# A change to a kernel

A Trainium2 kernel in raw Bass. Each change is traced through the code before it is run; then its result is given, and at the end why.

## The inputs

From the reference program:

~~~python
kernel_name = 'mk_flamingo_gated_d4_seqx_r4_0b0c73'
~~~

The reference program's inputs, by name, type and shape:

~~~text
x: float32 [2, 512, 512]
ctx_2048: float32 [2, 1024, 512]
mask_BxS2_ff1: float32 [2, 1024]
mask_BxS2_ik0: int32 [2, 1024]
g_xattn: float32 [4]
g_ffn: float32 [4]
L0_xattn_Wq: float32 [512, 512]
L0_xattn_bq: float32 [512]
L0_xattn_Wk: float32 [512, 512]
L0_xattn_bk: float32 [512]
L0_xattn_Wv: float32 [512, 512]
L0_xattn_bv: float32 [512]
L0_xattn_Wqf: float32 [64, 32]
L0_xattn_Wkf: float32 [64, 32]
L0_xattn_Wo: float32 [512, 512]
L0_xattn_bo: float32 [512]
L0_ffn_W_up: float32 [2048, 512]
L0_ffn_W_gate: float32 [2048, 512]
L0_ffn_W_down: float32 [512, 2048]
L1_xattn_Wq: float32 [512, 512]
L1_xattn_bq: float32 [512]
L1_xattn_Wk: float32 [512, 512]
L1_xattn_bk: float32 [512]
L1_xattn_Wv: float32 [512, 512]
L1_xattn_bv: float32 [512]
L1_xattn_Wo: float32 [512, 512]
L1_xattn_bo: float32 [512]
L1_xattn_ln_gamma: float32 [512]
L1_xattn_ln_beta: float32 [512]
L1_xattn_residual_scale: float32 []
L1_ffn_Wq: float32 [512, 512]
L1_ffn_keys: float32 [4, 128, 2, 64]
L1_ffn_e_down: float32 [4096, 512]
L1_ffn_e_up: float32 [4096, 512]
L2_xattn_wq: float32 [512, 512]
L2_xattn_bq: float32 [512]
L2_xattn_wkv: float32 [1024, 512]
L2_xattn_bkv: float32 [1024]
L2_xattn_wp: float32 [512, 512]
L2_xattn_bp: float32 [512]
L2_ffn_w_gate: float32 [512, 8]
L2_ffn_wi_0: float32 [8, 512, 256]
L2_ffn_wi_1: float32 [8, 512, 256]
L2_ffn_wo: float32 [8, 256, 512]
L3_xattn_Wq: float32 [512, 512]
L3_xattn_bq: float32 [512]
L3_xattn_Wk: float32 [512, 512]
L3_xattn_bk: float32 [512]
L3_xattn_Wv: float32 [512, 512]
L3_xattn_bv: float32 [512]
L3_xattn_Wo: float32 [512, 512]
L3_xattn_bo: float32 [512]
L3_ffn_gate_w: float32 [8, 512]
L3_ffn_shared_gate_w: float32 [1, 512]
L3_ffn_shared_gate_up_w: float32 [2816, 512]
L3_ffn_shared_down_w: float32 [512, 1408]
L3_ffn_w13: float32 [8, 704, 512]
L3_ffn_w2: float32 [8, 512, 352]
~~~

## The kernel

This version passes the check below. Parts that the changes do not touch are left out, as marked.

~~~python
import math
from contextlib import ExitStack, contextmanager
import concourse.bass as bass
from concourse import mybir
F32 = mybir.dt.float32
F32R = mybir.dt.float32r
U32 = mybir.dt.uint32
I32 = mybir.dt.int32
ALU = mybir.AluOpType
ACT = mybir.ActivationFunctionType
AX_X = mybir.AxisListType.X
P = 128
D = 512
DC = D // P
BATCH = 2
SEQ = 512
CTX = 1024
TOK = BATCH * SEQ
TILES = TOK // P
HALF = 512
HALVES = TOK // HALF
EPS_LN = 1e-5
EPS_TERNARY = 1e-8
NK = 128
PEER_HEADS = 4
KEY_ROWS = 32
# ... lines 27 to 32 stand in the diff
        self.prefix = ""
    def sem(self, name):
        return self.nc.alloc_semaphore(name=f"{self.prefix}_{name}")
def setup_block(env):
    nc, io = env.nc, env.io
    env.prefix = "setup"
    x_loaded, gates_loaded = env.sem("x_loaded"), env.sem("gates_loaded")
    zeroed, made, tanh_done = env.sem("zeroed"), env.sem("made"), env.sem("tanh_done")
    iota_done = env.sem("iota_done")
    iota = env.stack.enter_context(nc.sbuf_tensor("iota", [P, 8], I32))
    with nc.Block() as block:
        @block.sync
        def _(sp):
            sp.dma_start(env.x[:], io["x"].rearrange("b (t p) d -> p (b t) d", p=P)).then_inc(x_loaded, 16)
            sp.dma_start(env.gates[:, 0:4], io["g_xattn"].partition_broadcast(P)).then_inc(gates_loaded, 16)
            sp.dma_start(env.gates[:, 4:8], io["g_ffn"].partition_broadcast(P)).then_inc(gates_loaded, 16)
            sp.wait_ge(x_loaded, 16)
        @block.gpsimd
        def _(pool):
# ... lines 52 to 57 left out
            nc.gpsimd.affine_select(out=env.ident[:], in_=env.ident[:], compare_op=ALU.not_equal, fill=1.0,
                                    base=0, pattern=[[-1, P]], channel_multiplier=1).then_inc(made, 1)
# ... lines 60 to 65 left out
def store_block(env, out):
    nc = env.nc
    env.prefix = "store"
    stored = env.sem("stored")
# ... lines 70 to 78 left out
        self.taken = False
    def begin(self, env):
        self.stats_done, self.var_done = env.sem("tile_stats_done"), env.sem("tile_var_done")
        self.taken = True
# ... lines 83 to 88 left out
def norm_block(env, name, split=None, quantised=False, load_context=None, rows=None, early_loads=None, router=None):
    nc = env.nc
    env.prefix = f"{name}_norm"
    stats_done, var_done, sd_done = env.sem("stats_done"), env.sem("var_done"), env.sem("sd_done")
    rstd_done, xn_done, transposed = env.sem("rstd_done"), env.sem("xn_done"), env.sem("transposed")
    taken, env.tile_stats.taken = env.tile_stats.taken, False
    meanvar = env.tile_stats.meanvar
    copied, high_done, low_done = env.sem("copied"), env.sem("high_done"), env.sem("low_done")
    with ExitStack() as local:
# ... lines 98 to 102 left out
        top = local.enter_context(nc.sbuf_tensor(f"{name}_norm_top", [P, 2, 2], F32))
# ... lines 104 to 121 left out
                def link(ins):
                    count[0] += 1
                    ins.then_inc(links, 1)
                    dve.wait_ge(links, count[0])
# ... lines 126 to 187 left out
def ternary_scales(env, name, partial, scale, half, neg_half, gate, weight):
    nc, io = env.nc, env.io
    env.prefix = f"{name}_scales"
    G, E = io["w1"].shape[0], io["w1"].shape[2] // DC
# ... lines 192 to 217 left out
def ffn_block(env, name, chunks, weight, x_parts, ternary=None, peer=None, meanwhile=None, guest=None, last_loads=None, final=True):
    nc, io = env.nc, env.io
    env.prefix = name
    w1, w2, w3 = io["w1"], io.get("w2"), io["w3"]
    G, E = w1.shape[0], w1.shape[2] // DC
# ... lines 223 to 236 left out
        env.prefix = f"{name}_final"
        env.tile_stats.begin(env)
        env.prefix = name
    assert G % 2 == 0 or RAW == 1
    after = [range(k * TILES // STEPS, (k + 1) * TILES // STEPS) for k in range(STEPS)]
# ... lines 242 to 246 left out
    y_done = env.sem("y_done")
# ... lines 248 to 252 left out
        sums_done, added = env.sem("sums_done"), env.sem("added")
        kept_done, ended = env.sem("kept_done"), env.sem("ended")
    with ExitStack() as local:
        def sb(n, shape, dt=F32):
            return local.enter_context(nc.sbuf_tensor(f"{name}_{n}", shape, dt))
# ... lines 258 to 275 left out
            sums = sb("sums", [P, PEER_HEADS, E])
# ... lines 277 to 288 left out
        def routes_tile(dve, g, s, t):
            row = routes[s][:, t, :]
# ... lines 291 to 297 left out
            def add(h):
# ... lines 299 to 335 left out
        y_ps = local.enter_context(nc.psum_tensor(f"{name}_y", [P, YB, D], F32))
        def terms(a, b):
            return [(m, n) for m in range(len(a)) for n in range(len(b)) if m + n < 2]
        with nc.Block() as block:
# ... lines 340 to 490 left out
            def _(dve):
                def hidden_step(g, s, k):
                    if k < STEPS:
# ... lines 494 to 499 left out
                        nc.vector.tensor_tensor(out, silu_sb[0:m, b, :], hidden_ps[0:m, b, 1, :], ALU.mult).then_inc(
                            product_done, 1)
                    if SPLIT_DOWN and k:
                        c, h, b = (k - 1) // HALVES, (k - 1) % HALVES, (k - 1) % PAIRS
                        m, cols = chunks[c], slice(h * HALF, (h + 1) * HALF)
                        dve.wait_ge(high_done, g * STEPS + k)
# ... lines 506 to 512 stand in the diff
                                                   ALU.mult, ALU.add).then_inc(y_used, 1)
                def quantise_up(g, s, side):
# ... lines 515 to 572 left out
class Slots:
    def __init__(self, env, name, local, N):
        nc = env.nc
# ... lines 576 to 584 stand in the diff
        self.up_loaded = [env.sem(f"up_loaded{e}") for e in range(EXPERTS)]
        self.down_loaded = [env.sem(f"down_loaded{e}") for e in range(EXPERTS)]
    def load_router(self, env, sp):
        sp.dma_start(self.router[:], env.io["router"]).then_inc(self.router_loaded, 16)
    def scatter(self, env, pool):
        pool.wait_ge(self.placed, 1)
# ... lines 591 to 597 stand in the diff
    env.prefix = f"{name}_experts"
    EX, I = EXPERTS, SLOT_TILES + 1
    N = EX + (1 if shared else 0)
    rows_copied, logits_done, step, exp_done = env.sem("rows_copied"), env.sem("logits_done"), env.sem("step"), env.sem("exp_done")
    chosen, ranked, counting, ones_made = env.sem("chosen"), env.sem("ranked"), env.sem("counting"), env.sem("ones_made")
    iota_made = env.sem("iota_made")
    with ExitStack() as local:
        def sb(n, shape, dt=F32):
            return local.enter_context(nc.sbuf_tensor(f"{name}_{n}", shape, dt))
        logits_T = sb("logits_T", [N, TOK])
        logits, top, index = sb("logits", [P, TILES, N]), sb("top", [P, TILES, 8]), sb("index", [P, TILES, 8], U32)
        index_f, less_max, exps = sb("index_f", [P, TILES, 8]), sb("less_max", [P, TILES, 9]), sb("exps", [P, TILES, 9])
        total, inv, pick = sb("total", [P, TILES, 2]), sb("inv", [P, TILES, 2]), sb("pick", [P, PICKS, TILES, EX])
        slot, at = sb("slot", [P, TILES, EX]), sb("at", [P, PICKS, TILES])
        chain, earlier = sb("chain", [P, 3, 4 + TILES, EX]), sb("earlier", [P, 1 + TILES, EX])
        both = chain[:, 0, 4:4 + TILES, :]
        ones, before = sb("ones", [P, P]), sb("before", [P, P])
# ... lines 615 to 621 stand in the diff
            @block.sync
            def _(sp):
                first["sync"](sp)
# ... lines 625 to 638 left out
            def _(pool):
                nc.gpsimd.memset(ones[:], 1.0).then_inc(ones_made, 1)
                pool.wait_ge(ones_made, 1)
                nc.gpsimd.affine_select(out=before[:], in_=ones[:], compare_op=ALU.is_gt, fill=0.0, base=0,
                                        pattern=[[1, P]], channel_multiplier=-1).then_inc(ones_made, 1)
# ... lines 644 to 649 stand in the diff
                for h in range(HALVES):
                    act.wait_ge(slots.logits_made, h + 1)
                    nc.scalar.copy(logits_T[:, h * HALF:(h + 1) * HALF], slots.logits_ps[0:N, h, :]).then_inc(rows_copied, 1)
                first["scalar"](act)
                act.wait_ge(step, 1)
                nc.scalar.activation(exps[:, :, 0:N], less_max[:, :, 0:N], ACT.Exp).then_inc(exp_done, 1)
            @block.vector
            def _(dve):
                links = env.sem("links")
                count = [0]
                def link(ins, wait=True):
                    count[0] += 1
                    ins.then_inc(links, 1)
                    if wait:
                        dve.wait_ge(links, count[0])
                def spread(ap, n=EX):
                    return ap.to_broadcast([P, TILES, n])
# ... lines 667 to 681 left out
                if shared:
                    link(nc.vector.tensor_scalar(less_max[:, :, EX:N], logits[:, :, EX:N], -1.0, None, ALU.mult), wait=False)
                link(nc.vector.tensor_copy(index_f[:], index[:]))
                dve.sem_inc(step, 1)
                for p in range(PICKS):
                    link(nc.vector.tensor_tensor(pick[:, p], spread(index_f[:, :, p:p + 1]), across(env.iota8[:]),
                                                 ALU.is_equal), wait=(p == PICKS - 1))
                link(nc.vector.tensor_tensor(both, pick[:, 0], pick[:, 1], ALU.add))
                dve.sem_inc(chosen, 1)
                for n in range(3):
                    to = earlier[:, 1:, :] if n == 2 else chain[:, n + 1, 4:, :]
                    link(nc.vector.tensor_tensor(to, chain[:, n, 4:, :], chain[:, n, 4 - 2 ** n:4 + TILES - 2 ** n, :], ALU.add))
                dve.sem_inc(chosen, 1)
                dve.wait_ge(exp_done, 1)
                link(nc.vector.tensor_reduce(total[:, :, 0], exps[:, :, 0:2 if normalise else EX], AX_X, ALU.add),
                     wait=not shared)
                if shared:
                    link(nc.vector.tensor_scalar(total[:, :, 1:2], exps[:, :, EX:N], 1.0, None, ALU.add))
                n = 2 if shared else 1
# ... lines 701 to 709 stand in the diff
                link(nc.vector.tensor_reduce(tiles_of[:], over[:], AX_X, ALU.add))
                link(nc.vector.tensor_scalar(tiles_of[:], tiles_of[:], 1.0, None, ALU.max))
                link(nc.vector.tensor_tensor(over[:], upto[:], tiles_of[:].unsqueeze(1).to_broadcast([P, EX, EX]), ALU.mult))
                link(nc.vector.tensor_reduce(end[:], over[:], AX_X, ALU.add))
                link(nc.vector.tensor_tensor(first_slot[:], end[:], tiles_of[:], ALU.subtract), wait=False)
                link(nc.vector.tensor_tensor(past[:], count_f[:].unsqueeze(2).to_broadcast([P, I, EX]),
                                             end[:].unsqueeze(1).to_broadcast([P, I, EX]), ALU.is_ge))
# ... lines 717 to 729 stand in the diff
    chunks = [min(P, E - c) for c in range(0, E, P)]
    NCH = len(chunks)
    I = SLOT_TILES
# ... lines 733 to 766 stand in the diff
                    pe.wait_ge(x_loaded[i % XS], 16 * (i // XS + 1))
                    if i >= 2:
                        pe.wait_ge(x_copied, i - 1)
                    for c in range(DC):
                        last = nc.tensor.transpose(x_ps[:, i % 2, c, :], xg[:, i % XS, c * P:(c + 1) * P], env.ident[:])
                    last.then_inc(x_turned, 1)
                def up(i, expert, side):
                    if side == 0:
                        if i < EXPERTS:
                            pe.wait_ge(slots.up_loaded[i], 16 * 2)
# ... lines 777 to 817 left out
            def _(act):
# ... lines 819 to 832 left out
                for i in range(I):
# ... lines 834 to 838 left out
                    nc.scalar.activation(silu[:, i % 2, :], gate_ps[:, i % 2, 0:E], ACT.Silu).then_inc(silu_done, 1)
                    if i:
                        copy_hidden(i - 1)
                copy_hidden(I - 1)
            @block.gpsimd
            def _(pool):
# ... lines 845 to 876 stand in the diff
                        dve.wait_ge(h_turned, i - 1)
                    nc.vector.tensor_tensor(hidden[:, i % 2, :], silu[:, i % 2, :], up_ps[:, i % 2, 0:E],
                                            ALU.mult).then_inc(hidden_done, 1)
# ... lines 880 to 898 stand in the diff
    env.prefix = f"{name}_keys"
    H = PEER_HEADS
# ... lines 901 to 905 left out
    with ExitStack() as local:
        def sb(n, shape, dt=F32):
            return local.enter_context(nc.sbuf_tensor(f"{name}_{n}", shape, dt))
# ... lines 909 to 911 left out
        past, pairs, top = sb("past", [P, H, 8]), sb("pairs", [P, 2, H, 8, 8]), sb("top", [P, H, 8])
# ... lines 913 to 915 left out
        with nc.Block() as block:
# ... lines 917 to 991 left out
            def _(dve):
                links = env.sem("links")
                count = [0]
                def link(ins, wait=True):
                    count[0] += 1
                    ins.then_inc(links, 1)
                    if wait:
                        dve.wait_ge(links, count[0])
                nc.vector.memset(keys[:], 0.0).then_inc(keys_clear, 1)
                link(nc.vector.memset(extra[:], 0.0))
                def best_keys(t):
                    u = t % 2
                    dve.wait_ge(sims_done, t + 1)
                    for f in range(H):
                        for side in range(2):
                            link(nc.vector.max(best[:, u, f, side, :], full[:, u, f, side * NK:(side + 1) * NK]),
                                 wait=(f == H - 1 and side == 1))
                    dve.sem_inc(best_done, 1)
                    for f in range(H):
                        link(nc.vector.max_index(index[:, u, f, :], best[:, u, f, 0, :], full[:, u, f, 0:NK]),
                             wait=(f == H - 1))
# ... lines 1013 to 1041 left out
class GroupWeights:
    def __init__(self, env, name, local):
        def sb(n, shape):
            return local.enter_context(env.nc.sbuf_tensor(f"{name}_{n}", shape, F32))
        env.prefix = f"{name}_weights"
# ... lines 1047 to 1054 left out
def streamed_attention_block(env, name, aT, weights, keep_mask=None, wo_dram=None, rows_of_output=()):
    nc, io = env.nc, env.io
    env.prefix = f"{name}_attn"
# ... lines 1058 to 1102 left out
    place = {item: j for j, item in enumerate(bank_order())}
# ... lines 1104 to 1106 left out
    folded, ones_made, stack_ones, summed = env.sem("folded"), env.sem("ones_made"), env.sem("stack_ones"), env.sem("summed")
# ... lines 1108 to 1110 left out
    norm_done, added, taken, inverted = env.sem("norm_done"), env.sem("added"), env.sem("taken"), env.sem("inverted")
    with ExitStack() as local:
        def sb(n, shape, dt=F32):
            return local.enter_context(nc.sbuf_tensor(f"{name}_{n}", shape, dt))
# ... lines 1115 to 1117 left out
        values, probs = sb("values", [P, V_SLOTS, KT, P]), sb("probs", [P, P_SLOTS, HG, SEQ])
# ... lines 1119 to 1122 left out
        ones, inv, total = sb("ones", [P, HD]), sb("inv", [P, SEQ]), sb("total", [P, HG, SEQ])
# ... lines 1124 to 1133 left out
        with nc.Block() as block:
# ... lines 1135 to 1328 left out
            def _(pool):
                def normalise(n):
# ... lines 1331 to 1429 left out
def token_major_block(env, name, aT, heads_out):
    nc = env.nc
    env.prefix = f"{name}_back"
    turned, copied = env.sem("turned"), env.sem("copied")
    with nc.psum_tensor(f"{name}_back_ps", [P, 4, DC, P], F32) as ps, nc.Block() as block:
# ... lines 1435 to 1448 left out
def linear_attention_block(env, name, heads_out, ternary, partial, rows, scratch, values_by):
    nc, io = env.nc, env.io
    env.prefix = f"{name}_attn"
    HEADS, HD, FD = 16, 32, 64
    FG, HG = 4, 4
    VC = HD + 1
    KT, QT = CTX // P, SEQ // P
    CT = BATCH * KT
# ... lines 1457 to 1473 left out
    with ExitStack() as local:
        def sb(n, shape, dt=F32):
            return local.enter_context(nc.sbuf_tensor(f"{name}_{n}", shape, dt))
        def psum(n):
            return local.enter_context(nc.psum_tensor(f"{name}_{n}", [P, 2, HALF], F32))
        ctxT, values = env.ctxT, sb("values", [P, CT, HEADS, VC])
# ... lines 1480 to 1482 left out
        kT, qT = sb("kT", [P, BATCH * CTX]), sb("qT", [P, TOK])
        kf, qf = sb("kf", [P, 2, HG * FD]), sb("qf", [P, MAPPED, SEQ])
        kv = sb("kv", [P, BATCH, 2, PAIR])
# ... lines 1486 to 1492 stand in the diff
            @block.sync
            def _(sp):
                def load_weights(f):
                    for to, of in ((wk, "wk"), (wq, "wq"), (bk, "bk"), (bq, "bq")):
                        sp.dma_start(to[:], io[of][bass.ds(f, 1)].rearrange("g p n -> p (g n)")).then_inc(w_loaded, 16)
                def load_abs(f):
                    for m, w in enumerate(ternary[:2]):
                        sp.dma_start(abs_in[:, m], w[bass.ds(f * 2, 2)].rearrange("g p n -> p g n")).then_inc(abs_loaded, 16)
                    sp.dma_start(abs_in[:, 2].rearrange("p g (r n) -> p (g r) n", n=D),
                                 ternary[2].rearrange("g (r p) n -> p (g r) n", p=P)[:, bass.ds(f * 4, 4), :]).then_inc(
                                     abs_loaded, 16)
                def load_rows(f):
                    for m in range(GUESTS):
                        sp.dma_start(rows_in[:, m, :], rows[m][bass.ds(f, 1)].rearrange("g p n -> p (g n)")).then_inc(
                            rows_loaded, 16)
                def store_rows(f):
                    sp.dma_start(scratch[0][bass.ds(f, 1)].rearrange("g p n -> p (g n)"), rows_T[:, 0, :]).then_inc(
                        rows_stored, 16)
                    sp.dma_start(scratch[1][:, :, bass.ds(f * P, P)],
                                 rows_T[:, 1, :].rearrange("p (c n) -> p c n", c=DC)).then_inc(rows_stored, 16)
                load_weights(0)
                sp.dma_start(mask[:], io["mask_f"]).then_inc(maps_loaded, 16)
                sp.wait_ge(cleared, 4)
                for h in range(HG):
                    for to, of in ((wqf, "wqf"), (wkf, "wkf")):
# ... lines 1518 to 1526 stand in the diff
                    sp.wait_ge(proj_done, 2 + PRODUCTS * (f - 1) + K_PARTS + Q_PARTS + GUESTS)
                    store_rows(f - 1)
                    load_rows(f)
                    sp.wait_ge(abs_done, 3 * f)
                    load_abs(f)
# ... lines 1532 to 1538 stand in the diff
                for t in range(CT):
                    if t % KT == 0:
                        pe.wait_ge(ctx_loaded[t // KT], 16)
# ... lines 1542 to 1622 left out
            @block.vector
            def _(dve):
                nc.vector.memset(wqf[:], 0.0).then_inc(cleared, 1)
# ... lines 1626 to 1632 stand in the diff
                    dve.wait_ge(v_psum, t + 1)
                    nc.vector.tensor_tensor(values[:, t, :, 0:HD], kf_ps[:, t % 2, :].rearrange("p (h e) -> p h e", e=HD),
                                            bv[:].rearrange("p (h e) -> p h e", e=HD), ALU.add).then_inc(v_done, 1)
                dve.wait_ge(maps_loaded, 16 * (2 * HG + 1))
                dve.sem_inc(kf_done, 2)
                dve.sem_inc(kv_step, 2)
                dve.sem_inc(kv_copied, 4)
                dve.sem_inc(norm_done, 2)
                with dve.Fori(0, FG) as f:
                    steps = [0]
                    def link(ins):
                        steps[0] += 1
                        ins.then_inc(rows_step, 1)
                        dve.wait_ge(rows_step, ROW_STEPS * f + steps[0])
                    dve.wait_ge(rows_loaded, 16 * GUESTS * (f + 1))
                    quantise_rows(nc, link, rows_in[:], rows_in[:], rows_top, rows_tmp)
                    dve.sem_inc(rows_ready, GUESTS)
# ... lines 1650 to 1653 left out
                    for t in range(CT):
# ... lines 1655 to 1658 left out
                        if t % KT == KT - 1:
                            b = t // KT
                            dve.wait_ge(kv_step, CT * f + t + 1 + 2)
                            for j in range(2):
                                for half in range(2):
                                    rows, cols = slice(64 * half, 64 * half + 64), slice(VC * half, VC * (half + 1))
# ... lines 1665 to 1679 left out
    nc, io = env.nc, env.io
    env.prefix = f"{name}_mask"
# ... lines 1682 to 1698 left out
def quantise_rows(nc, link, src, dst, top, tmp):
    MAGIC = 1.5 * 2 ** 23
    rows = src.shape[1]
    s, inv = top[:, 0, :], top[:, 1, :]
# ... lines 1703 to 1706 left out
    link(nc.vector.tensor_reduce(s, src, AX_X, ALU.max, apply_absolute_value=True))
# ... lines 1708 to 1712 left out
def output_block(env, name, heads_out, gate, wo_dram, quantised=False, after_norm=False, feature_major=False, early=None):
    nc, io = env.nc, env.io
    env.prefix = f"{name}_out"
    loaded, ready, turned, copied = env.sem("loaded"), env.sem("ready"), env.sem("turned"), env.sem("copied")
    y_done, y_used, var_done, sd_done = env.sem("y_done"), env.sem("y_used"), env.sem("var_done"), env.sem("sd_done")
# ... lines 1718 to 1723 left out
    with ExitStack() as local:
        def sb(n, shape, dt=F32):
            return local.enter_context(nc.sbuf_tensor(f"{name}_{n}", shape, dt))
# ... lines 1727 to 1736 left out
        y_ps = local.enter_context(nc.psum_tensor(f"{name}_out_ps", [P, 2, D], F32))
# ... lines 1738 to 1809 left out
                def link(ins):
                    count[0] += 1
                    ins.then_inc(links, 1)
                    dve.wait_ge(links, count[0])
# ... lines 1814 to 1857 left out
def build(nc, io, out, stages):
    with ExitStack() as stack:
        env = Env(nc, stack, io)
        env.x = stack.enter_context(nc.sbuf_tensor("x", [P, TILES, D], F32))
        env.ident = stack.enter_context(nc.sbuf_tensor("ident", [P, P], F32))
        env.gates = stack.enter_context(nc.sbuf_tensor("gates", [P, 8], F32))
        env.tanh_gates = stack.enter_context(nc.sbuf_tensor("tanh_gates", [P, 8], F32))
        env.iota8 = stack.enter_context(nc.sbuf_tensor("iota8", [P, 8], F32))
        env.eps_ln = stack.enter_context(nc.sbuf_tensor("eps_ln", [P, 1], F32))
# ... lines 1867 to 1874 stand in the diff
        def sublayer():
            with nc.cleanup_on_exit(), ExitStack() as local:
# ... lines 1877 to 1879 left out
        def attention_layer(name, gate, **kinds):
            with sublayer() as local:
                sb = lambda n, s, d=F32: local.enter_context(nc.sbuf_tensor(n, s, d))
# ... lines 1883 to 1904 left out
                else:
                    weights = GroupWeights(env, name, local)
# ... lines 1907 to 1909 left out
                if linear:
                    env.io["mask_f"] = io["mask_f"]
                    rows = [io[f"L2_attn_{n}"].rearrange("(f p) n -> f p n", p=P) for n in ("wq_rows", "wp_rows")]
                    linear_attention_block(env, name, heads_out, [io[f"L0_ffn_w{m}"] for m in (1, 2, 3)], abs_sums, rows,
                                           scratch, (wv, bv, wv_loaded))
                else:
# ... lines 1916 to 1918 left out
                    streamed_attention_block(env, name, heads_out, weights, keep_mask, env.io["wo"], early)
# ... lines 1920 to 1922 left out
                output_block(env, name, heads_out, gate, env.io["wo"], quantised, kinds.get("after_norm", False),
                             feature_major=not linear and not quantised, early=0 if linear else 1 + len(early))
        def x_halves(name, local):
            return [local.enter_context(nc.sbuf_tensor(f"{name}_x_{n}", [P, DC, TOK], F32R)) for n in ("high", "low")]
        @contextmanager
        def x_hat(name, x_parts, early_loads=None):
# ... lines 1929 to 1935 stand in the diff
                E = w1.shape[2] // DC
                full = E // P
                slots = Slots(env, name, local, EXPERTS + (1 if shared else 0))
                def up_tile():
                    return local.enter_context(nc.sbuf_tensor(f"{name}_up_all", [P, EXPERTS, 2, DC * E], F32))
                def down_tile():
                    return local.enter_context(nc.sbuf_tensor(f"{name}_down_all", [P, EXPERTS, -(-E // P), D], F32))
                def load_up(sp, up_sb, e):
                    for side, w in enumerate((w1, w2)):
                        sp.dma_start(up_sb[:, e, side, :], w[e]).then_inc(slots.up_loaded[e], 16)
                def load_down(sp, down_sb, e):
                    sp.dma_start(down_sb[:, e, 0:full, :],
                                 w3[e, 0:full * P, :].rearrange("(c p) n -> p c n", p=P)).then_inc(slots.down_loaded[e], 16)
                    if E % P:
                        sp.dma_start(down_sb[0:E % P, e, full, :], w3[e, full * P:E, :]).then_inc(slots.down_loaded[e], 16)
                if shared:
                    up_sb = up_tile()
                    def all_up(sp):
                        for e in range(EXPERTS):
                            load_up(sp, up_sb, e)
                    def all_down(sp):
# ... lines 1957 to 1968 stand in the diff
                            env.io[n] = io[f"{name}_shared_{n}"]
# ... lines 1970 to 1976 stand in the diff
                        for e in range(EXPERTS):
                            load_up(sp, up_sb, e)
# ... lines 1979 to 1990 stand in the diff
            layer("L0_ffn", "w1", "w2", "w3")
            with sublayer() as local:
                sb = lambda n, s, d=F32: local.enter_context(nc.sbuf_tensor(n, s, d))
                scale, half, neg_half = sb("scale", [P, 3]), sb("half", [P, 3]), sb("neg_half", [P, 3])
                weight = sb("weight", [P, 1])
                ternary_scales(env, "L0_ffn", abs_sums, scale, half, neg_half, env.tanh_gates[:, 4:5], weight)
                x_parts = x_halves("L0_ffn", local)
                with x_hat("L0_ffn", x_parts):
# ... lines 1999 to 2002 left out
        if "L1_ffn" in stages:
            with sublayer() as local:
                sb = lambda n, s, d=F32: local.enter_context(nc.sbuf_tensor(n, s, d))
                layer("L1_ffn", "w1", "w3", "wq", "keys")
                G = io["L1_ffn_w1"].shape[0]
                sims, bar = sb("sims", [P, TILES, PEER_HEADS, KEY_ROWS + NK]), sb("bar", [P, TILES * PEER_HEADS])
                extra = sb("extra", [P, G, TILES])
                x_parts = x_halves("L1_ffn", local)
                def score_keys(first):
                    with nc.sbuf_tensor("L1_ffn_wq", [P, DC, D], F32) as wq:
# ... lines 2013 to 2016 left out
                        with x_hat("L1_ffn", x_parts, load_queries):
                            product_keys_block(env, "L1_ffn", sims, bar, extra, G, first, (wq, wq_loaded))
                ffn_block(env, "L1_ffn", [P] * 4, env.tanh_gates[:, 5:6], x_parts, peer=(sims, bar, extra),
                          meanwhile=score_keys)
# ... lines 2021 to 2031 stand in the diff
    import numpy as np
    def up(w, group):
        g = w.shape[0] // group
        return w.reshape(g, group, DC, P).transpose(0, 3, 2, 1).reshape(g, P, DC * group)
    def rows(w):
        return w.reshape(DC, P, w.shape[1]).transpose(1, 0, 2)
# ... lines 2038 to 2078 left out
def kernel(**inputs):
# ... lines 2080 to 2082 left out
    arrays, io = {}, {}
    for name, a in lay_out(inputs).items():
        arrays[f"in_{name}"] = a
        io[name] = nc.dram_tensor(f"in_{name}", a.shape, mybir.dt.from_np(a.dtype), kind="ExternalInput").ap()
# ... lines 2087 to 2090 left out
~~~

## The check

Each version is built for the chip and then run in the instruction-level simulator with its race detector on. The run must end, and the outputs must be finite and agree with the reference within bounds. A version can fail by a data race, a semaphore race, a deadlock, NaN or inf, wrong values, a read of memory that it has not written, or a refusal by the build. The simulator fills memory that was never written with NaN and refuses most reads of bytes that still belong to an earlier tile.

## Change 1, to the kernel above

~~~diff
--- before.py
+++ after.py
@@ -27,6 +27,8 @@
 TIES = 1.0 - 2.0 ** -22
 EXPERTS, PICKS = 8, 2
 SLOT_TILES = (TOK * PICKS - 1) // P + EXPERTS
+ROW = D + 1 + 2 * PICKS
+TOKEN, PICKED = D, D + 1
 class Env:
     def __init__(self, nc, stack, io):
         self.nc, self.stack, self.io = nc, stack, io
@@ -506,7 +508,7 @@
                         nc.vector.tensor_tensor(h_parts[1][0:m, s, c, cols], product[0:m, b, :],
                                                 h_parts[0][0:m, s, c, cols].bitcast(F32), ALU.subtract).then_inc(hidden_done, 1)
                 def output(g, t):
-                    w = weight[:, 0:1] if len(weight.shape) == 2 else weight[:, t, bass.ds(g, 1)]
+                    w = weight[:, 0:1] if len(weight.shape) == 2 else weight[:, t, 0:1]
                     dve.wait_ge(y_done, g * TILES + t + 1)
                     dve.wait_ge(y_used, g * TILES + t + 1)
                     nc.vector.scalar_tensor_tensor(env.x[:, t, :], y_ps[:, t % YB, :], w, env.x[:, t, :],
@@ -576,9 +578,10 @@
         def sb(n, shape, dt=F32):
             return local.enter_context(nc.sbuf_tensor(f"{name}_{n}", shape, dt))
         self.router, self.N = sb("router", [P, DC, N]), N
-        self.rows = sb("rows", [P, TILES, D])
-        self.place, self.weight = sb("place", [P, PICKS, TILES], U32), sb("pick_weight", [P, PICKS, TILES])
+        self.rows = sb("rows", [P, TILES, ROW])
+        self.place, self.owner = sb("place", [P, PICKS, TILES], U32), sb("owner", [P, SLOT_TILES + 1])
         self.expert_of = sb("expert_of", [P, SLOT_TILES + 1], I32)
+        self.x_slots = env.x_slots[name]
         env.prefix = f"{name}_slots"
         self.placed, self.scattered = env.sem("placed"), env.sem("scattered")
         self.router_loaded, self.logits_made = env.sem("router_loaded"), env.sem("logits_made")
@@ -591,7 +594,7 @@
         for p in range(PICKS):
             for t in range(TILES):
                 env.nc.gpsimd.indirect_dma_start(
-                    env.x_slots, bass.IndirectOffsetOnAxis(ap=self.place[:, p, t:t + 1], axis=0),
+                    self.x_slots, bass.IndirectOffsetOnAxis(ap=self.place[:, p, t:t + 1], axis=0),
                     self.rows[:, t, :], None).then_inc(self.scattered, 16)
 def expert_weights_block(env, name, shared, normalise, gate, weight, first, slots):
     nc, io = env.nc, env.io
@@ -615,7 +618,8 @@
         count_i, count_f = sb("count_i", [P, I], I32), sb("count_f", [P, I])
         over, tiles_of, upto = sb("over", [P, EX, 8]), sb("tiles_of", [P, EX]), sb("upto", [P, EX, EX])
         bounds, end, first_slot = sb("bounds", [P, 8]), sb("end", [P, EX]), sb("first_slot", [P, EX])
-        past, owner = sb("past", [P, I, EX]), sb("owner", [P, I])
+        past, owner = sb("past", [P, I, EX]), slots.owner
+        token_i = sb("token_i", [P, TILES], I32)
         ps = local.enter_context(nc.psum_tensor(f"{name}_router_ps", [P, TILES, 16], F32))
         rank_ps = local.enter_context(nc.psum_tensor(f"{name}_rank_ps", [P, TILES + 1, EX], F32))
         with nc.Block() as block:
@@ -644,6 +648,10 @@
                 nc.gpsimd.iota(count_i[:], pattern=[[1, I]], base=0, channel_multiplier=0).then_inc(iota_made, 1)
                 pool.wait_ge(iota_made, 1)
                 nc.gpsimd.tensor_copy(count_f[:], count_i[:]).then_inc(counting, 1)
+                nc.gpsimd.iota(token_i[:], pattern=[[P, TILES]], base=0, channel_multiplier=1).then_inc(iota_made, 1)
+                pool.wait_ge(iota_made, 2)
+                nc.gpsimd.tensor_copy(slots.rows[:, :, TOKEN], token_i[:]).then_inc(iota_made, 1)
+                pool.wait_ge(iota_made, 3)
                 first["gpsimd"](pool)
             @block.scalar
             def _(act):
@@ -701,9 +709,11 @@
                 link(nc.vector.reciprocal(inv[:, :, 0:n], total[:, :, 0:n]))
                 link(nc.vector.tensor_scalar(inv[:, :, 0:n], inv[:, :, 0:n], gate, None, ALU.mult))
                 for p in range(PICKS):
-                    link(nc.vector.tensor_tensor(slots.weight[:, p, :], exps[:, :, p], inv[:, :, 0], ALU.mult), wait=False)
+                    link(nc.vector.tensor_copy(slots.rows[:, :, PICKED + 2 * p], index_f[:, :, p]), wait=False)
+                    link(nc.vector.tensor_tensor(slots.rows[:, :, PICKED + 2 * p + 1], exps[:, :, p], inv[:, :, 0], ALU.mult),
+                         wait=False)
                 if shared:
-                    link(nc.vector.tensor_copy(weight[:], spread(inv[:, :, 1:2], shared)), wait=False)
+                    link(nc.vector.tensor_copy(weight[:], inv[:, :, 1:2]), wait=False)
                 dve.wait_ge(ranked, 1)
                 link(nc.vector.tensor_tensor(over[:], rank_ps[:, TILES, :].unsqueeze(2).to_broadcast([P, EX, 8]),
                                              bounds[:].unsqueeze(1).to_broadcast([P, EX, 8]), ALU.is_gt))
@@ -717,13 +727,14 @@
                 link(nc.vector.tensor_scalar(first_slot[:], first_slot[:], float(P), None, ALU.mult), wait=False)
                 link(nc.vector.tensor_reduce(owner[:], past[:], AX_X, ALU.add))
                 link(nc.vector.tensor_tensor(slot[:], rank_ps[:, 0:TILES, :], across(first_slot[:]), ALU.add), wait=False)
-                link(nc.vector.tensor_scalar(slots.expert_of[:], owner[:], EX - 1.0, None, ALU.min))
+                link(nc.vector.tensor_scalar(owner[:], owner[:], EX - 1.0, None, ALU.min))
+                link(nc.vector.tensor_copy(slots.expert_of[:], owner[:]), wait=False)
                 for p in range(PICKS):
                     link(nc.vector.tensor_tensor(pick[:, p], pick[:, p], slot[:], ALU.mult), wait=(p == PICKS - 1))
                 link(nc.vector.tensor_reduce(at[:], pick[:], AX_X, ALU.add))
                 link(nc.vector.tensor_copy(slots.place[:], at[:]))
                 dve.sem_inc(slots.placed, 1)
-def routed_block(env, name, slots, weights, load_weights, E, out=None):
+def routed_block(env, name, slots, weights, load_weights, E, sums, last):
     nc = env.nc
     env.prefix = f"{name}_routed"
     up_sb, down_sb = weights
@@ -733,34 +744,36 @@
     XS, YS = 3, 2
     DOWN_LOADS = (E >= P) + (E % P > 0)
     x_loaded = [env.sem(f"x_loaded{n}") for n in range(XS)]
-    stored = [env.sem(f"stored{n}") for n in range(YS)]
-    back = [env.sem(f"back{n}") for n in range(PICKS * TILES)]
+    kept, summed, weighed = env.sem("kept"), env.sem("summed"), env.sem("weighed")
+    back = [env.sem(f"back{n}") for n in range(TILES)]
+    weight_step = env.sem("weight_step")
     x_turned, x_copied, gate_done, up_done = env.sem("x_turned"), env.sem("x_copied"), env.sem("gate_done"), env.sem("up_done")
     silu_done, hidden_done = env.sem("silu_done"), env.sem("hidden_done")
     h_turned, h_copied = env.sem("h_turned"), env.sem("h_copied")
-    if out is None:
+    if not last:
         env.tile_stats.begin(env)
-    y_done, y_copied, added, out_stored = env.sem("y_done"), env.sem("y_copied"), env.sem("added"), env.sem("out_stored")
+    y_done, y_copied = env.sem("y_done"), env.sem("y_copied")
     with ExitStack() as local:
         def sb(n, shape, dt=F32):
             return local.enter_context(nc.sbuf_tensor(f"{name}_{n}", shape, dt))
         def psum(n, shape):
             return local.enter_context(nc.psum_tensor(f"{name}_{n}", shape, F32))
-        xg, xgT = sb("xg", [P, XS, D]), sb("xgT", [P, 2, DC, P])
+        xg, xgT = sb("xg", [P, XS, ROW]), sb("xgT", [P, 2, DC, P])
+        token, mine, tile_weight = sb("token", [P, I], U32), sb("mine", [P, PICKS]), sb("tile_weight", [P, I])
         silu, hidden, hiddenT = sb("silu_out", [P, 2, E]), sb("hidden_rows", [P, 2, E]), sb("hiddenT", [P, 2, NCH, P])
-        y_sb, yg = sb("y_sb", [P, YS, D]), sb("yg", [P, TILES, D])
-        taken = (slots.rows, yg)
+        y_sb = sb("y_sb", [P, YS, D])
         x_ps, h_ps, y_ps = psum("x_ps", [P, 2, DC, P]), psum("h_ps", [P, DC, P]), psum("y_rows", [P, D])
         gate_ps, up_ps = psum("gate_ps", [P, 2, 512]), psum("up_ps", [P, 2, 512])
         with nc.Block() as block:
             @block.sync
             def _(sp):
+                sp.dma_start(sums.rearrange("(t p) d -> p t d", p=P), env.x[:]).then_inc(kept, 16)
                 load_weights(sp)
-                if out is not None:
+                sp.wait_ge(kept, 16)
+                sp.wait_ge(summed, 16 * I)
+                if not last:
                     for t in range(TILES):
-                        sp.wait_ge(added, PICKS * (t + 1))
-                        sp.dma_start(out[:, t, :], env.x[:, t, :]).then_inc(out_stored, 16)
-                    sp.wait_ge(out_stored, 16 * TILES)
+                        sp.dma_start(env.x[:, t, :], sums[t * P:(t + 1) * P, :]).then_inc(back[t], 16)
             @block.tensor
             def _(pe):
                 def turn_x(i):
@@ -845,32 +858,48 @@
                 def load_x(i):
                     if i >= XS:
                         pool.wait_ge(x_turned, i - XS + 1)
-                    nc.gpsimd.dma_start(xg[:, i % XS, :], env.x_slots[i * P:(i + 1) * P, :]).then_inc(x_loaded[i % XS], 16)
-                def store_y(i):
+                        pool.wait_ge(weighed, i - XS + 1)
+                    nc.gpsimd.dma_start(xg[:, i % XS, :], slots.x_slots[i * P:(i + 1) * P, :]).then_inc(x_loaded[i % XS], 16)
+                def add_y(i):
                     pool.wait_ge(y_copied, i + 1)
-                    nc.gpsimd.dma_start(env.y_slots[i * P:(i + 1) * P, :], y_sb[:, i % YS, :]).then_inc(stored[i % YS], 16)
+                    if i:
+                        pool.wait_ge(summed, 16 * i)
+                    else:
+                        pool.wait_ge(kept, 16)
+                    nc.gpsimd.indirect_dma_start(
+                        sums, bass.IndirectOffsetOnAxis(ap=token[:, i:i + 1], axis=0), y_sb[:, i % YS, :], None,
+                        bounds_check=TOK - 1, oob_is_err=False, compute_op=ALU.add).then_inc(summed, 16)
                 pool.wait_ge(slots.scattered, 16 * PICKS * TILES)
                 for i in range(XS):
                     load_x(i)
                 for i in range(I):
                     if i + XS < I:
                         load_x(i + XS)
-                    store_y(i)
-                for n in range(YS):
-                    pool.wait_ge(stored[n], 16 * ((I - n + YS - 1) // YS))
-                for t in range(TILES):
-                    for p in range(PICKS):
-                        nc.gpsimd.indirect_dma_start(
-                            taken[p][:, t, :], None, env.y_slots,
-                            bass.IndirectOffsetOnAxis(ap=slots.place[:, p, t:t + 1], axis=0)).then_inc(back[PICKS * t + p], 16)
+                    add_y(i)
+                pool.wait_ge(summed, 16 * I)
             @block.vector
             def _(dve):
                 def copy_y(i):
                     dve.wait_ge(y_done, i + 1)
                     if i >= YS:
-                        dve.wait_ge(stored[i % YS], 16 * (i // YS))
-                    nc.vector.tensor_copy(y_sb[:, i % YS, :], y_ps[:]).then_inc(y_copied, 1)
+                        dve.wait_ge(summed, 16 * (i - YS + 1))
+                    nc.vector.tensor_scalar(y_sb[:, i % YS, :], y_ps[:], tile_weight[:, i:i + 1], None, ALU.mult).then_inc(
+                        y_copied, 1)
+                def weigh(i):
+                    dve.wait_ge(x_loaded[i % XS], 16 * (i // XS + 1))
+                    row = xg[:, i % XS, :]
+                    nc.vector.tensor_copy(token[:, i:i + 1], row[:, TOKEN:TOKEN + 1]).then_inc(weight_step, 1)
+                    nc.vector.tensor_scalar(mine[:], row[:, PICKED:PICKED + 2 * PICKS:2], slots.owner[:, i:i + 1], None,
+                                            ALU.is_equal).then_inc(weight_step, 1)
+                    dve.wait_ge(weight_step, 4 * i + 2)
+                    nc.vector.tensor_tensor(mine[:], mine[:], row[:, PICKED + 1:PICKED + 2 * PICKS:2], ALU.mult).then_inc(
+                        weight_step, 1)
+                    dve.wait_ge(weight_step, 4 * i + 3)
+                    nc.vector.tensor_reduce(tile_weight[:, i:i + 1], mine[:], AX_X, ALU.add).then_inc(weight_step, 1)
+                    dve.wait_ge(weight_step, 4 * i + 4)
+                    dve.sem_inc(weighed, 1)
                 for i in range(I):
+                    weigh(i)
                     dve.wait_ge(silu_done, i + 1)
                     dve.wait_ge(up_done, i + 1)
                     if i >= 2:
@@ -880,19 +909,10 @@
                     if i:
                         copy_y(i - 1)
                 copy_y(I - 1)
-                for t in range(TILES):
-                    for p in range(PICKS):
-                        n = PICKS * t + p
-                        dve.wait_ge(back[n], 16)
-                        if p:
-                            dve.wait_ge(added, n)
-                        nc.vector.scalar_tensor_tensor(env.x[:, t, :], taken[p][:, t, :], slots.weight[:, p, t:t + 1],
-                                                       env.x[:, t, :], ALU.mult, ALU.add).then_inc(added, 1)
-                    if out is None:
-                        dve.wait_ge(added, PICKS * (t + 1))
+                if not last:
+                    for t in range(TILES):
+                        dve.wait_ge(back[t], 16)
                         env.tile_stats.take(env, dve, t)
-                dve.wait_ge(added, PICKS * TILES)
-                if out is None:
                     env.tile_stats.finish(dve)
 def product_keys_block(env, name, sims, bar, extra, G, first, query_weights):
     nc, io = env.nc, env.io
@@ -1486,7 +1506,7 @@
         inv = sb("inv", [P, 2, HG, 1])
         abs_in, rows_in = sb("abs_in", [P, 3, 2, DC * 256]), sb("rows_in", [P, GUESTS, D])
         rows_T, rows_top, rows_tmp = sb("rows_T", [P, GUESTS, D]), sb("rows_top", [P, 2, GUESTS]), sb("rows_tmp", [P, GUESTS, D])
-        blank = sb("blank", [P, D])
+        blank = sb("blank", [P, ROW])
         blank_made, blank_stored = env.sem("blank_made"), env.sem("blank_stored")
         proj_ps, kf_ps, kv_ps, o_ps = psum("proj_ps"), psum("kf_ps"), psum("kv_ps"), psum("o_ps")
         with nc.Block() as block:
@@ -1518,9 +1538,10 @@
                         sp.dma_start(to[HD * h:HD * (h + 1), FD * h:FD * (h + 1)], io[of]).then_inc(maps_loaded, 16)
                 load_rows(0)
                 load_abs(0)
-                sp.wait_ge(blank_made, 1)
-                for i in range(SLOT_TILES):
-                    sp.dma_start(env.x_slots[i * P:(i + 1) * P, :], blank[:]).then_inc(blank_stored, 16)
+                sp.wait_ge(blank_made, 2)
+                for x_slots in env.x_slots.values():
+                    for i in range(SLOT_TILES):
+                        sp.dma_start(x_slots[i * P:(i + 1) * P, :], blank[:]).then_inc(blank_stored, 16)
                 with sp.Fori(1, FG) as f:
                     sp.wait_ge(proj_done, 2 + PRODUCTS * (f - 1) + K_PARTS + Q_PARTS)
                     load_weights(f)
@@ -1532,7 +1553,7 @@
                 sp.wait_ge(proj_done, 2 + PRODUCTS * (FG - 1) + K_PARTS + Q_PARTS + GUESTS)
                 store_rows(FG - 1)
                 sp.wait_ge(rows_stored, 1 + 16 * GUESTS * FG)
-                sp.wait_ge(blank_stored, 16 * SLOT_TILES)
+                sp.wait_ge(blank_stored, 16 * SLOT_TILES * len(env.x_slots))
             @block.tensor
             def _(pe):
                 pe.wait_ge(wv_loaded, 32)
@@ -1626,7 +1647,8 @@
                 nc.vector.memset(wkf[:], 0.0).then_inc(cleared, 1)
                 nc.vector.memset(kv[:], 0.0).then_inc(cleared, 1)
                 nc.vector.memset(values[:, :, :, HD:VC], 1.0).then_inc(cleared, 1)
-                nc.vector.memset(blank[:], 0.0).then_inc(blank_made, 1)
+                nc.vector.memset(blank[:, 0:D], 0.0).then_inc(blank_made, 1)
+                nc.vector.memset(blank[:, D:ROW], float(TOK)).then_inc(blank_made, 1)
                 dve.wait_ge(cleared, 4)
                 dve.wait_ge(wv_loaded, 32)
                 for t in range(CT):
@@ -1867,8 +1889,9 @@
         abs_sums = stack.enter_context(nc.sbuf_tensor("abs_sums", [P, 3, D // P], F32))
         scratch = (nc.dram_tensor("wq_scratch", (D // P, P, D), F32, kind="Internal").ap(),
                    nc.dram_tensor("wp_scratch", (P, DC, D), F32, kind="Internal").ap())
-        env.x_slots, env.y_slots = (nc.dram_tensor(n, (SLOT_TILES * P, D), F32, kind="Internal").ap()
-                                    for n in ("x_slots", "y_slots"))
+        env.x_slots = {n: nc.dram_tensor(f"{n}_x_slots", (SLOT_TILES * P, ROW), F32, kind="Internal").ap()
+                       for n in ("L2_ffn", "L3_ffn")}
+        x_sums = nc.dram_tensor("x_sums", (TOK, D), F32, kind="Internal").ap()
         env.tile_stats = TileStats(env)
         setup_block(env)
         @contextmanager
@@ -1929,7 +1952,7 @@
             with nc.sbuf_tensor(f"{name}_xT", [P, DC, TOK], F32) as env.xT:
                 norm_block(env, name, split=x_parts, early_loads=early_loads)
                 yield
-        def expert_layer(name, gate, shared, normalise, last=None):
+        def expert_layer(name, gate, shared, normalise, sums, last=False):
             with sublayer() as local:
                 layer(name, "w1", "w2", "w3", "router")
                 w1, w2, w3 = (env.io[n] for n in ("w1", "w2", "w3"))
@@ -1957,12 +1980,12 @@
                         for e in range(EXPERTS):
                             load_down(sp, down_sb, e)
                     with ExitStack() as dense:
-                        weight = dense.enter_context(nc.sbuf_tensor(f"{name}_weight", [P, TILES, shared], F32))
+                        weight = dense.enter_context(nc.sbuf_tensor(f"{name}_weight", [P, TILES, 1], F32))
                         x_parts = x_halves(name, dense)
                         def route(first):
                             with nc.sbuf_tensor(f"{name}_xT", [P, DC, TOK], F32) as env.xT, \
                                     nc.psum_tensor(f"{name}_logits_ps", [P, HALVES, HALF], F32) as slots.logits_ps:
-                                norm_block(env, name, split=x_parts, rows=slots.rows, router=slots,
+                                norm_block(env, name, split=x_parts, rows=slots.rows[:, :, 0:D], router=slots,
                                            early_loads=lambda sp: slots.load_router(env, sp))
                                 expert_weights_block(env, name, shared, normalise, gate, weight, first, slots)
                         for n in ("w1", "w2", "w3"):
@@ -1970,7 +1993,7 @@
                         ffn_block(env, name, [P], weight, x_parts, meanwhile=route,
                                   guest=lambda pool: slots.scatter(env, pool), last_loads=all_up, final=False)
                     down_sb = down_tile()
-                    routed_block(env, name, slots, (up_sb, down_sb), all_down, E, last)
+                    routed_block(env, name, slots, (up_sb, down_sb), all_down, E, sums, last)
                 else:
                     up_sb, down_sb = up_tile(), down_tile()
                     def load_all(sp):
@@ -1979,12 +2002,12 @@
                             load_down(sp, down_sb, e)
                     with nc.sbuf_tensor(f"{name}_xT", [P, DC, TOK], F32) as env.xT, \
                             nc.psum_tensor(f"{name}_logits_ps", [P, HALVES, HALF], F32) as slots.logits_ps:
-                        norm_block(env, name, rows=slots.rows, router=slots,
+                        norm_block(env, name, rows=slots.rows[:, :, 0:D], router=slots,
                                    early_loads=lambda sp: slots.load_router(env, sp))
                         expert_weights_block(env, name, shared, normalise, gate, None,
                                              {"sync": load_all, "scalar": lambda act: None,
                                               "gpsimd": lambda pool: slots.scatter(env, pool)}, slots)
-                    routed_block(env, name, slots, (up_sb, down_sb), lambda sp: None, E)
+                    routed_block(env, name, slots, (up_sb, down_sb), lambda sp: None, E, sums, last)
         if "L0_attn" in stages:
             attention_layer("L0_attn", env.tanh_gates[:, 0:1], linear=True)
         if "L0_ffn" in stages:
@@ -2021,11 +2044,12 @@
         if "L2_attn" in stages:
             attention_layer("L2_attn", env.tanh_gates[:, 2:3], quantised=True)
         if "L2_ffn" in stages:
-            expert_layer("L2_ffn", env.tanh_gates[:, 6:7], 0, True)
+            expert_layer("L2_ffn", env.tanh_gates[:, 6:7], 0, True, x_sums)
         if "L3_attn" in stages:
             attention_layer("L3_attn", env.tanh_gates[:, 3:4])
         if "L3_ffn" in stages:
-            expert_layer("L3_ffn", env.tanh_gates[:, 7:8], io["L3_ffn_shared_w1"].shape[0], False, out.rearrange("b (t p) d -> p (b t) d", p=P))
+            expert_layer("L3_ffn", env.tanh_gates[:, 7:8], io["L3_ffn_shared_w1"].shape[0], False,
+                         out.rearrange("b s d -> (b s) d"), last=True)
         else:
             store_block(env, out)
 def lay_out(inputs):
~~~

### Trace

1. Inventory, in diff order.
- Constants: ROW = 512+1+4 = 517, TOKEN = 512, PICKED = 513.
- `output` in ffn_block: weight column fixed at `0:1`.
- Slots: `rows` widens to [P,8,517]; `weight` goes, `owner` [P,24] comes; `x_slots` is chosen by name.
- `scatter`: destination `self.x_slots`.
- expert_weights_block: `owner` now lives in slots; new `token_i`; an iota and a copy on pool with `iota_made` 2 and 3; picks and weights go into `slots.rows`; `weight` copy of one column; owner clamped in place, then copied to `expert_of`.
- routed_block: `kept`, `summed`, `weighed`, `weight_step`, eight `back`; `xg` widened; `token`, `mine`, `tile_weight` new; `yg`, `taken`, `added`, `stored`, `out_stored` removed; accumulating scatter into `sums`.
- linear attention: `blank` is [P,517], two memsets, 46 stores.
- build: two x_slots tensors, `x_sums`; callers pass `sums` and `last`; rows passed as `[:, :, 0:D]`.

2. Shared weight. Does fixing column 0 lose anything? Before, `spread(inv[:, :, 1:2], shared)` put one value in every group column. Now `weight` is [P,TILES,1] and `output` reads `weight[:, t, 0:1]` for each g, the same number. The other ffn callers give two-dimensional weights and take the first branch.

3. Row contents. Who writes columns 512..516 of each row before the scatter? Pool: `iota(token_i, pattern=[[P, TILES]], channel_multiplier=1)` gives 128t+p, waits for 2, copies to column 512, waits for 3, then calls `first["gpsimd"]`. Setup loads x as "(b t) p", so row 128t+p of the flattened batch is the right index. DVE writes columns 513, 515 (index) and 514, 516 (weight), unwaited; later links wait for the running count, which includes them, before `dve.sem_inc(slots.placed, 1)`. `scatter` waits for placed. Columns 0..511 come from norm_block, an earlier block; its row writes are not printed. Pool and DVE write disjoint columns. All five extra columns have a writer.

4. Does pool need waits inside its chain? Iota → wait 2 → copy → wait 3 respects the GpSimd rule, and both instructions have completion waits. `iota_made` has its first wait at 1 before the second increment is issued, so no wait is ambiguous.

5. Owner. `reduce(owner)` is waited; `slot` is not waited, then the clamp is waited, then `expert_of` is copied from the clamped value. Its missing wait is covered by the next waited `pick` link, long before placed. Float owner holds 0..7 on every partition, since `count_f` and `end` are the same on all.

6. Blank rows. `blank[:, 0:D]` = 0, columns 512.. = 1024.0; each memset adds 1 and sp waits for 2. Stores: 2×23, wait 16·46 = 736, which matches `16 * SLOT_TILES * len(env.x_slots)`. Could L3 see stale L2 rows, whose token fields would now be live? Each layer has its own DRAM tensor, so untouched rows still say 1024. Those stores finish in L0_attn.

7. weigh(i). Waits x_loaded[i%3] at 16(i//3+1). Token copy and is_equal add to 2; wait 4i+2; multiply, wait 4i+3; reduce, wait 4i+4; then weighed. For i=0: 2,3,4. For i=10: 42,43,44. For i=22: 90,91,92. Slices: 513:517:2 gives 513, 515; 514:517:2 gives 514, 516; both [P,2], matching `mine`. The scalar `slots.owner[:, i:i+1]` is [P,1] fp32. A blank row compares 1024 with 0..7, giving weight 0. `mine` is reused only after 4i+4. The casting copy to U32 of 0..1024 is exact. Everything is in SBUF, with no missing same-engine wait.

8. xg reuse. load_x(3) waits x_turned ≥ 1 and weighed ≥ 1; load_x(22) waits both ≥ 20, i.e. tile 19, same slot. Both readers of slot 0 have passed their x_loaded wait before the next increment on it, so no semaphore race arises. Load shape is [P,517] on both sides.

9. y_sb. copy_y(i) writes slot i%2 after `summed >= 16(i-1)`: i=2 needs 16, tile 0's scatter; i=22 needs 336, tile 20's. add_y(i) waits y_copied i+1. The DVE operation reads PSUM y_ps, with an SBUF scalar, and writes SBUF: legal. The token and tile_weight writes precede y_copied through the 4i+4 wait.

10. Accumulation order. The Trainium skill's DMA page warns that an accumulate reads its destination then writes later, and that repeated indices in one scatter lose addends. Across scatters: add_y(0) waits kept 16, add_y(i) waits summed 16i, so one is in flight. Within one: a tile belongs to one expert and a token's two picks differ, so real indices are unique; blanks all name 1024, above `bounds_check=TOK - 1` with `oob_is_err=False`. Does summed suffer from two in-flight DMAs sharing it? No, issue of i follows the full 16i. The accumulate is issued from gpsimd, which that page requires.

11. Deadlock. Pool trip i: load_x(i+3) needs weigh(i), which on DVE follows copy_y(i-2), needing summed 16(i-3), from pool trip i-4. add_y(i) needs copy_y(i), in DVE trip i+1, after weigh(i+1), whose load was issued by trip i-2 or the prologue. First trip: loads 0..2, then load 3 on weighed 1, then add_y(0) on y_copied 1, reached with tile 1 already loaded. Last: copy_y(22) needs summed 16·21 = 336, from add_y(20). PE's middle lines are left out, but `turn_x(i)` itself waits for tile i's load and, from i = 2, for `x_copied` i-1. No cycle appears.

12. Sync side. `sums <- env.x` is issued first; in L3 the shared experts' additions to env.x ended in an earlier block. For L2, sp waits kept and summed 368 before loading env.x back, so neither the earlier read of env.x nor the last accumulate overlaps. DVE waits back[t] ≥ 16 before `take`. For L3 the output is `sums` itself and sp and pool both wait 368. All of `sums` is written by `kept` before any accumulate reads it.

13. Layout of `out`: "b s d -> (b s) d" then "(t p) d -> p t d" gives the token order of step 3. The view begins at offset zero with 512-element rows.

14. Removed names: `taken`, `stored`, `added`, `yg` have no remaining printed use. Space: rows grow 160 B, owner and token_i about 130 B, while routed loses 16 KiB of yg; the growth is small and the total cannot be formed.

15. Weighing. Nothing printed leads to a failure. The riskiest access is the accumulating scatter into `sums`, closed by `pool.wait_ge(summed, 16 * i)` together with the kept wait and the 1024 filler rows. Residual doubt lies in builder acceptance of the scatter options and in the unseen norm and PE lines. The forecast is a pass.

Verdict before the run: it passes the check (chance of passing: 84 in 100).

### Result

The version passed the check. It also gave the right result on a Trainium2 chip.

## Why change 1 passed

A near version read memory that it had not written, or went out of bounds:

~~~text
RuntimeError: Attempt to read data for sbuf tensor L2_ffn_rows (id: 181) accessed memory that's potentially conflicting with
  - L2_attn_xT (line 1905, 
~~~

From that version to this one:

~~~diff
--- before.py
+++ after.py
@@ -28,5 +28,5 @@
 EXPERTS, PICKS = 8, 2
 SLOT_TILES = (TOK * PICKS - 1) // P + EXPERTS
-ROW = D + 8
+ROW = D + 1 + 2 * PICKS
 TOKEN, PICKED = D, D + 1
 class Env:
@@ -893,5 +893,5 @@
                                             ALU.is_equal).then_inc(weight_step, 1)
                     dve.wait_ge(weight_step, 4 * i + 2)
-                    nc.vector.tensor_tensor(mine[:], mine[:], row[:, PICKED + 1:PICKED + 1 + 2 * PICKS:2], ALU.mult).then_inc(
+                    nc.vector.tensor_tensor(mine[:], mine[:], row[:, PICKED + 1:PICKED + 2 * PICKS:2], ALU.mult).then_inc(
                         weight_step, 1)
                     dve.wait_ge(weight_step, 4 * i + 3)
~~~

The easiest place to break was the widened row. `slots.rows` is [P, 8, ROW], and `scatter` sends the whole of `self.rows[:, t, :]`, so every column must have a writer.

With `ROW = D + 1 + 2 * PICKS` = 517 the columns are 0..516. `norm_block` is handed `slots.rows[:, :, 0:D]`, which is 0..511. Pool's copy into `slots.rows[:, :, TOKEN]` fills 512. Vector's writes at `PICKED + 2 * p` and `PICKED + 2 * p + 1` fill 513 and 515, then 514 and 516. `slots.placed` is raised after Vector's writes, and Pool waits for its own copy before `first["gpsimd"](pool)`, so all of them precede the scatter.

The near version had `ROW = D + 8` = 520. Its other differing line, the slice ending at `PICKED + 1 + 2 * PICKS`, names the same columns 514 and 516. Nothing printed writes columns 517..519 of `slots.rows`, yet the scatter reads them. The message names a read of `L2_ffn_rows` in memory potentially conflicting with `L2_attn_xT`. That is the refused read of an earlier tile's bytes; it names no reading instruction, so the scatter is the likely reader.

The deciding rule is the checker's, as the message shows it: for most reads of SBUF, the bytes read must have been written by their present owner. Those padding columns are read by no computation in the code. A chip run of the near version is not run.

The trace in hindsight. Step 3 decided it: it listed a writer for each of columns 512..516 and found none missing, though it did not point out that the exact width ROW = 517 is what makes this so.

Step 14 is false where it says the names "have no remaining printed use": `stored` still stands in `store_block`, `taken` in `norm_block` and `streamed_attention_block`, and `added` in `ffn_block` and `streamed_attention_block`, as separate locals. It holds inside `routed_block`.

Step 2 rested on left-out lines for the L0 call, step 3 for the norm writes, and step 10 for the two picks differing. Step 10 also took the skipping of index 1024 on trust. The simulator pass and the correct chip run settle the open doubt about the builder accepting the scatter options, and support that skip.

To carry over. When a change widens a buffer that a DMA sends whole, list the writer of every column up to the exact declared width, padding included, before the first send.
